# A change to a kernel

A Trainium2 kernel in raw Bass. Each change is traced through the code before it is run; then its result is given, and at the end why.

## The inputs

From the reference program:

~~~python
kernel_name = 'mk_cond_resid_d2_seqx_r8_608aa7'
~~~

The reference program's inputs, by name, type and shape:

~~~text
x: float32 [32, 32, 512]
itok_B_2_6: int32 [32]
itok_B_8_3872: int32 [32]
L0_cond_W_gate: float32 [1376, 512]
L0_cond_W_up: float32 [1376, 512]
L0_cond_W_down: float32 [512, 1376]
L0_cond_A_gate: float32 [1, 16, 16, 512]
L0_cond_B_gate: float32 [1, 16, 1376, 16]
L0_cond_A_up: float32 [1, 16, 16, 512]
L0_cond_B_up: float32 [1, 16, 1376, 16]
L0_cond_A_down: float32 [1, 16, 16, 1376]
L0_cond_B_down: float32 [1, 16, 512, 16]
L1_cond_log_dt: float32 [32]
L1_cond_C: float32 [32, 64, 2]
L1_cond_log_A_real: float32 [32, 64]
L1_cond_A_imag: float32 [32, 64]
L1_cond_D: float32 [32]
~~~

## The kernel

This version passes the check below. Parts that the changes do not touch are left out, as marked.

~~~python
import math
from contextlib import ExitStack
import numpy as np
import concourse.bass as bass
from concourse import mybir
from concourse.alu_op_type import AluOpType as ALU
F32 = mybir.dt.float32
F32R = mybir.dt.float32r
I32 = mybir.dt.int32
ACT = mybir.ActivationFunctionType
P = 128
NB, NN, H, F = 32, 32, 512, 1376
WARM = 4
WD_FIRST = 3
RANK, NAD = 16, 16
LORA_SCALE = 0.5
FC = -(-F // P)
KC = H // P
GB = P // RANK
NG = NB // GB
GT = GB * NN
TOK = NB * NN
HT = TOK // 2
NPART = (FC + 1) // 2
MODES = 64
LA, LJ = 16, 32
PAD = P
QN = 4
NQ = 4
SBUF0 = 16512
C_J, C_PHE, C_PHU, C_PHV, C_RANK, C_BLOCK, C_POS = 0, 32, 34, 36, 38, 39, 47
NCONST = C_POS + KC
# ... lines 33 to 37 left out
PI_IN = 3.1415925
ROUND = 1.5 * 2.0 ** 23
def constants():
    c = np.zeros((P, NCONST), np.float32)
    p = np.arange(P)
    imag = p // MODES
    c[:, C_J:C_J + LJ] = np.arange(LJ)
    for col, turns in ((C_PHE, (0.25, 0.0)), (C_PHU, (0.25, 0.5)), (C_PHV, (0.0, 0.25))):
        c[:, col] = np.array(turns)[imag]
        c[:, col + 1] = np.array(turns)[imag] * 2.0 * math.pi
    c[:, C_RANK] = p % RANK
    c[:, C_BLOCK:C_BLOCK + GB] = LORA_SCALE * (p[:, None] // RANK == np.arange(GB))
    c[:, C_POS:C_POS + KC] = (P - 1 - p[:, None]) + P * np.arange(KC)
    return c
def program(nc, x_t, x_rev, w_gu, w_d, a_gu, a_d, b_gu, b_d, idx_row, ints, params, skip, consts, out):
    ctx = ExitStack()
    with ctx:
        def sem(name):
            return ctx.enter_context(nc.semaphore(name))
        def at(name, kib, shape, dt=F32):
            return nc.alloc_sbuf_tensor_at(name, shape, dt, offset=SBUF0 + int(kib * 1024))
        ctx.enter_context(nc.sbuf_tensor("slab", [P, (205 * 1024) // 4], F32))
        b_raw = at("b_raw", 0, [P, NPART, NG, 2 * 2 * P])
        x_raw = at("x_raw", 16, [P, KC, TOK])
        agu_raw = at("agu_raw", 32, [P, NB, 2 * KC * RANK])
# ... lines 63 to 66 left out
        b_hi = [at(f"b_hi{s}", 56 - 8 * s, [P, NG, 2 * P], F32R) for s in range(2)]
        b_lo = [at(f"b_lo{s}", 60 - 8 * s, [P, NG, 2 * P], F32R) for s in range(2)]
        w_hi = [at(f"w_hi{s}", 64 + 8 * s, [P, 2 * KC, P], F32R) for s in range(2)]
        w_lo = [at(f"w_lo{s}", 68 + 8 * s, [P, 2 * KC, P], F32R) for s in range(2)]
        w_raw = [at(f"w_raw{s}", 80 + 4 * s, [P, 2 * KC, P]) for s in range(2)]
# ... lines 72 to 78 left out
        t_mask = at("t_mask", 88, [P, 2, TOK])
        silu = [at(f"silu{s}", 88 + 4 * s, [P, TOK]) for s in range(2)]
# ... lines 81 to 84 left out
        hid = at("hid", 102, [P, 2, FC * HT])
        agu_hi = [at(f"agu_hi{g}", 102 + 8 * g, [P, 2 * KC, P], F32R) for g in range(NG)]
        agu_lo = [at(f"agu_lo{g}", 106 + 8 * g, [P, 2 * KC, P], F32R) for g in range(NG)]
# ... lines 88 to 98 left out
        t_hi = at("t_hi", 178, [P, 2, TOK], F32R)
        t_lo = at("t_lo", 186, [P, 2, TOK], F32R)
        x_res = at("x_res", 178, [P, KC, TOK])
        sm = at("sm", 194, [P, 40, NN])
        wd_hi = [at(f"wd_hi{s}", 194 + 4 * s, [P, H], F32R) for s in range(2)]
        wd_lo = [at(f"wd_lo{s}", 196 + 4 * s, [P, H], F32R) for s in range(2)]
        cst = at("cst", 202, [P, NCONST])
        ints_sb = at("ints_sb", 202.25, [P, NB + NG], I32)
        idx_sb = at("idx_sb", 202.5, [1, NB], I32)
        skip_sb = at("skip_sb", 202.75, [1, NN])
        rows_f = at("rows_f", 203, [P, NG])
        rows = at("rows", 203.125, [P, NPART + 1, NG], I32)
        mask = at("mask", 203.25, [P, KC, NB])
        lens_f = at("lens_f", 203.75, [P, NB])
        zeros = at("zeros", 204, [NN, PAD])
        junk = at("junk", 204.5, [NN, 1])
        ang_g = at("ang_g", 48, [P, 2 * NN * LA])
        turn_g = at("turn_g", 52, [P, 2 * NN * LA])
        warm = at("warm", 56, [P, HT])
        amp_g = at("amp_g", 199, [P, NN * LA])
        banks = ctx.enter_context(nc.psum_tensor("banks", [P, 8, HT], F32))
        k_pad = nc.dram_tensor("k_pad", (NN, PAD + H), F32, kind="Internal").ap()
        d_small = sem("d_small")
        d_idx = sem("d_idx")
        d_x = [sem(f"d_x{k}") for k in range(KC)]
        d_w = [sem(f"d_w{s}") for s in range(2)]
        d_agu = [sem(f"d_agu{g}") for g in range(NG)]
        d_b = sem("d_b")
        d_ad = sem("d_ad")
        d_bd = sem("d_bd")
# ... lines 129 to 136 left out
        warm_used = sem("warm_used")
        xh_done = sem("xh_done")
        xl_done = sem("xl_done")
        aguh_done = sem("aguh_done")
        agul_done = sem("agul_done")
        la_done = sem("la_done")
        tm_done = sem("tm_done")
        th_done = sem("th_done")
        tl_done = sem("tl_done")
        wh_done = sem("wh_done")
        wl_done = sem("wl_done")
        bh_done = sem("bh_done")
        bl_done = sem("bl_done")
        w_used = sem("w_used")
        gu_done = sem("gu_done")
        silu_done = sem("silu_done")
        hid_done = sem("hid_done")
# ... lines 154 to 183 left out
        s_e = sem("s_e")
        block = ctx.enter_context(nc.Block())
        def spread(ap, dims):
            return bass.AP(tensor=ap.tensor, offset=ap.offset, ap=[list(ap.ap[0])] + dims)
        names = ("are dt x_ k_ r_ p_ s_ ai cr ci ar th r1 ra ea tnh sh sn em cm zre zim den rden "
# ... lines 189 to 194 left out
        def small(name, width=1):
            return sm[:, slot[name]:slot[name] + width, :].rearrange("p a b -> p (a b)")
        def c_col(i):
            return cst[:, i:i + 1]
        @block.sync
        def _(sp):
            def load_toeplitz(q, turn_):
                first = k_pad[0:1, 0:1]
                src = bass.AP(tensor=first.tensor, offset=(turn_ * NQ + q) * QN * (PAD + H) + PAD - (P - 1),
                              ap=[[1, P], [PAD + H, QN], [1, H]])
                sp.dma_start(toep[q][:], src).then_inc(d_t[q], 16)
            sp.dma_start(x_raw[:, 0, :], x_t[:, 0, :]).then_inc(d_x[0], 16)
            sp.dma_start(w_raw[0][:], w_gu[0]).then_inc(d_w[0], 16)
            sp.dma_start(idx_sb[:], idx_row).then_inc(d_idx, 16)
            for k in range(1, KC):
                sp.dma_start(x_raw[:, k, :], x_t[:, k, :]).then_inc(d_x[k], 16)
            sp.dma_start(ints_sb[:], ints).then_inc(d_small, 16)
            sp.dma_start(cst[:], consts).then_inc(d_small, 16)
            sp.dma_start(sm[:, 0:5, :].rearrange("p a b -> p (a b)"), params).then_inc(d_small, 16)
            sp.dma_start(skip_sb[:], skip).then_inc(d_small, 16)
            sp.wait_ge(d_idx, 16)
            for g in range(NG):
# ... lines 217 to 219 left out
                for i, ad in enumerate(ads):
                    sp.dma_start(agu_raw[:, g * GB + i:g * GB + i + 1, :],
                                 a_gu[bass.ds(ad, 1), :, :].rearrange("o p c -> p o c")).then_inc(d_agu[g], 16)
                if g == 0:
                    sp.dma_start(w_raw[1][:], w_gu[1]).then_inc(d_w[1], 16)
            def load_w(j, s):
                sp.wait_ge(wh_done, j - 1)
                sp.wait_ge(wl_done, j - 1)
                sp.dma_start(w_raw[s][:], w_gu[bass.ds(j, 1)].rearrange("o p c f -> p (o c) f")).then_inc(d_w[s], 16)
            with sp.Fori(0, 3) as i:
                load_w(2 * i + 2, 0)
                load_w(2 * i + 3, 1)
            load_w(8, 0)
            sp.wait_ge(bh_done, 6)
            sp.wait_ge(bl_done, 6)
            with sp.Fori(0, NG) as g:
                _, ads = nc.values_load_multi_w_load_instructions(
                    idx_sb[0:1, bass.ds(g * GB, GB)], engines=[mybir.EngineType.SP], min_val=0, max_val=NAD - 1,
                    skip_runtime_bounds_check_because="an adaptor's index")
                for i, ad in enumerate(ads):
                    sp.dma_start(ad_raw[:, bass.ds(g * GB + i, 1), :],
                                 a_d[bass.ds(ad, 1), :, :].rearrange("o p c -> p o c")).then_inc(d_ad, 16)
            load_w(9, 1)
            load_w(10, 0)
            sp.wait_ge(bh_done, FC)
            sp.wait_ge(bl_done, FC)
            sp.wait_ge(gu_done, FC - 1)
            sp.dma_start(wd_raw[:, 0:WD_FIRST, :], w_d[:, 0:WD_FIRST, :]).then_inc(d_wd[0], 16)
            sp.dma_start(wd_raw[:, WD_FIRST:FC, :], w_d[:, WD_FIRST:FC, :]).then_inc(d_wd[1], 16)
            sp.wait_ge(gu_done, FC)
            sp.dma_start(x_res[:], x_rev).then_inc(d_xres, 16)
            sp.wait_ge(zeros_ready, 1)
# ... lines 252 to 267 left out
        def _(pool):
            chain = [0]
            def link(ins):
                chain[0] += 1
                ins.then_inc(pool_chain, 1)
                pool.wait_ge(pool_chain, chain[0])
            def gather_part(part):
                for g in range(NG):
                    nc.gpsimd.indirect_dma_start(
                        out=b_raw[:, part, g, :], out_offset=None, in_=b_gu,
                        in_offset=bass.IndirectOffsetOnAxis(ap=rows[:, part, g:g + 1], axis=0)).then_inc(d_b, 16)
            def split_w(j, s):
                pool.wait_ge(wh_done, j + 1)
                if not (isinstance(j, int) and j < 2):
                    pool.wait_ge(w_used, j - 1)
                nc.gpsimd.tensor_tensor(w_lo[s][:], w_raw[s][:], w_hi[s][:].bitcast(F32),
                                        ALU.subtract).then_inc(wl_done, 1)
            pool.wait_ge(idx_ready, 1)
            gather_part(0)
            def split_agu(g):
                pool.wait_ge(aguh_done, g + 1)
                nc.gpsimd.tensor_tensor(
                    agu_lo[g][:].rearrange("p c (b r) -> p c b r", r=RANK),
                    agu_raw[:, g * GB:(g + 1) * GB, :].rearrange("p b (c r) -> p c b r", r=RANK),
                    agu_hi[g][:].bitcast(F32).rearrange("p c (b r) -> p c b r", r=RANK),
                    ALU.subtract).then_inc(agul_done, 1)
            split_agu(0)
            split_agu(1)
            pool.wait_ge(s_rates, 1)
            nc.gpsimd.tensor_tensor(
                amp[:].rearrange("p (h j) -> p h j", j=LJ), spread(small("ar"), [[1, NN], [0, LJ]]),
                spread(cst[:, C_J:C_J + LJ], [[0, NN], [1, LJ]]), ALU.mult).then_inc(s_ampin, 1)
            nc.gpsimd.tensor_tensor(
                amp_g[:].rearrange("p (h a) -> p h a", a=LA), spread(small("ar32"), [[1, NN], [0, LA]]),
                spread(cst[:, C_J:C_J + LA], [[0, NN], [1, LA]]), ALU.mult).then_inc(s_ampin, 1)
            split_agu(2)
            split_w(1, 1)
            split_agu(3)
            pool.wait_ge(s_amp, 1)
            pool.wait_ge(s_sin, 1)
            nc.gpsimd.tensor_tensor(ssm_e[:].rearrange("p h j -> p (h j)"), turn[:], amp[:],
                                    ALU.mult).then_inc(s_e, 1)
            pool.wait_ge(s_amp, 2)
            pool.wait_ge(s_sin, 2)
            pool.wait_ge(s_cs, 1)
            u_, v_ = turn_g[:, 0:NN * LA], turn_g[:, NN * LA:2 * NN * LA]
            weight = {n: spread(small(n), [[1, NN], [0, LA]]) for n in ("sre", "sim")}
            ha = "p (h a) -> p h a"
            link(nc.gpsimd.tensor_tensor(u_, u_, amp_g[:], ALU.mult))
            link(nc.gpsimd.tensor_tensor(v_, v_, amp_g[:], ALU.mult))
            link(nc.gpsimd.tensor_tensor(u_.rearrange(ha, a=LA), u_.rearrange(ha, a=LA), weight["sre"], ALU.mult))
            link(nc.gpsimd.tensor_tensor(v_.rearrange(ha, a=LA), v_.rearrange(ha, a=LA), weight["sim"], ALU.mult))
            nc.gpsimd.tensor_tensor(ssm_g[:].rearrange("p h a -> p (h a)"), u_, v_, ALU.subtract).then_inc(s_e, 1)
            pool.wait_ge(d_b, 64)
            gather_part(1)
            pool.wait_ge(d_b, 128)
            pool.wait_ge(xh_done, KC)
            pool.wait_ge(xl_done, KC)
            gather_part(2)
            split_w(2, 0)
            split_w(3, 1)
            for part in range(3, NPART):
                pool.wait_ge(d_b, 64 * part)
                gather_part(part)
                split_w(2 * part - 2, 0)
                split_w(2 * part - 1, 1)
            split_w(10, 0)
            def split_wd(u, j, s):
                pool.wait_ge(wdh_done, u + 1)
                if isinstance(u, int) and u < 2:
                    pool.wait_ge(s_e, 2)
                else:
                    pool.wait_ge(down_used, u - 1)
                nc.gpsimd.tensor_tensor(wd_lo[s][:], wd_raw[:, bass.ds(j, 1), :].rearrange("p o c -> p (o c)"), wd_hi[s][:].bitcast(F32),
                                        ALU.subtract).then_inc(wdl_done, 1)
            split_wd(0, 0, 0)
            pool.wait_ge(gu_done, FC)
            for g in range(NG):
                nc.gpsimd.indirect_dma_start(
                    out=bd_raw[:, g, :], out_offset=None, in_=b_d,
                    in_offset=bass.IndirectOffsetOnAxis(ap=rows[:, NPART, g:g + 1], axis=0)).then_inc(d_bd, 16)
            split_wd(1, 1, 1)
            split_wd(2, 2, 0)
            for g in range(NG):
                pool.wait_ge(bdh_done, g + 1)
                nc.gpsimd.tensor_tensor(bd_lo[:, g, :], bd_raw[:, g, :], bd_hi[:, g, :].bitcast(F32),
                                        ALU.subtract).then_inc(bdl_done, 1)
                split_wd(3 + g, 3 + g, (3 + g) % 2)
            with pool.Fori(0, 2) as i:
# ... lines 357 to 363 left out
        def _(act):
            act.wait_ge(zeros_ready, 1)
            nc.scalar.activation(junk[:], zeros[:, 0:1], ACT.Exp)
            def split_w(j, s):
                if isinstance(j, int):
                    act.wait_ge(d_w[s], 16 * (j // 2 + 1))
                if not (isinstance(j, int) and j < 2):
                    act.wait_ge(w_used, j - 1)
                nc.scalar.copy(w_hi[s][:], w_raw[s][:]).then_inc(wh_done, 1)
            def split_b(pair, s):
                act.wait_ge(d_b, 64 * (pair + 1))
                if not (isinstance(pair, int) and pair == 0):
                    act.wait_ge(gu_done, 2 * pair + s - 1)
                nc.scalar.copy(b_hi[s][:], b_raw[:, bass.ds(pair, 1), :, s * 2 * P:(s + 1) * 2 * P].rearrange(
                    "p o g c -> p (o g) c")).then_inc(bh_done, 1)
            def make_silu(j, s):
                act.wait_ge(gu_done, j + 1)
                if not (isinstance(j, int) and j < 2):
                    act.wait_ge(hid_done, j - 1)
                nc.scalar.activation(silu[s][:], banks[:, 4 * s:4 * s + 2, :].rearrange("p h t -> p (h t)"),
                                     ACT.Silu).then_inc(silu_done, 1)
            def split_x(k):
                act.wait_ge(d_x[k], 16)
                nc.scalar.copy(x_hi[:, k, :], x_raw[:, k, :]).then_inc(xh_done, 1)
            def split_agu(g):
                act.wait_ge(d_agu[g], 16 * GB)
                nc.scalar.copy(agu_hi[g][:].rearrange("p c (b r) -> p c b r", r=RANK),
                               agu_raw[:, g * GB:(g + 1) * GB, :].rearrange("p b (c r) -> p c b r", r=RANK),
                               ).then_inc(aguh_done, 1)
            split_x(0)
            split_w(0, 0)
            for k in range(1, KC):
                split_x(k)
            split_agu(0)
            split_agu(1)
            act.wait_ge(s_rates, 1)
            nc.scalar.activation(small("ea"), small("ar"), ACT.Exp).then_inc(s_exp1, 1)
            nc.scalar.activation(small("tnh"), small("ar"), ACT.Tanh, scale=0.5).then_inc(s_exp1, 1)
            split_w(1, 1)
            split_agu(2)
            act.wait_ge(s_ampin, 2)
            nc.scalar.activation(amp[:], amp[:], ACT.Exp).then_inc(s_amp, 1)
            nc.scalar.activation(amp_g[:], amp_g[:], ACT.Exp).then_inc(s_amp, 1)
            split_agu(3)
            nc.scalar.activation(small("sh"), small("r1"), ACT.Sin, scale=0.5).then_inc(s_exp1, 1)
            nc.scalar.activation(small("sn"), small("r1"), ACT.Sin).then_inc(s_exp1, 1)
            act.wait_ge(s_ang, 1)
            nc.scalar.activation(turn[:], ang[:], ACT.Sin).then_inc(s_sin, 1)
            act.wait_ge(s_ang, 2)
            nc.scalar.activation(turn_g[:], ang_g[:], ACT.Sin).then_inc(s_sin, 1)
            for i in range(4):
                act.wait_ge(tm_done, i + 1)
                hb = slice((i // 2) * HT, (i // 2 + 1) * HT)
                nc.scalar.copy(t_hi[:, i % 2, hb], t_mask[:, i % 2, hb]).then_inc(th_done, 1)
            act.wait_ge(warm_used, 1)
            split_b(0, 0)
            act.wait_ge(s_e, 2)
            split_b(0, 1)
            split_w(2, 0)
            make_silu(0, 0)
            split_b(1, 0)
            make_silu(1, 1)
            split_w(3, 1)
            split_b(1, 1)
            make_silu(2, 0)
            with act.Fori(0, 3) as i:
                act.wait_ge(d_w[0], 16 * (i + 3))
                split_w(2 * i + 4, 0)
                split_b(i + 2, 0)
                make_silu(2 * i + 3, 1)
                act.wait_ge(d_w[1], 16 * (i + 3))
                split_w(2 * i + 5, 1)
                split_b(i + 2, 1)
                make_silu(2 * i + 4, 0)
            split_w(10, 0)
            split_b(5, 0)
            make_silu(9, 1)
            def split_wd(u, j, s):
                if isinstance(u, int) and u in (0, WD_FIRST):
                    act.wait_ge(d_wd[u // WD_FIRST], 16)
                if isinstance(u, int) and u < 2:
                    act.wait_ge(s_e, 2)
                else:
                    act.wait_ge(down_used, u - 1)
                nc.scalar.copy(wd_hi[s][:], wd_raw[:, bass.ds(j, 1), :].rearrange("p o c -> p (o c)")).then_inc(wdh_done, 1)
            def split_ad(j, s):
                if isinstance(j, int) and j < 2:
                    act.wait_ge(d_ad, 16 * NB)
                    act.wait_ge(bl_done, 8)
                    act.wait_ge(bh_done, 8)
                else:
                    act.wait_ge(down_used, j - 1)
                nc.scalar.copy(ad_hi[s][:].rearrange("p (b r) -> p b r", r=RANK),
                               ad_raw[:, :, bass.ds(j * RANK, RANK)]).then_inc(adh_done, 1)
            def split_ha(j, s):
                if isinstance(j, int) and j == 0:
                    act.wait_ge(w_used, 10)
                elif isinstance(j, int) and j == 1:
                    act.wait_ge(gu_done, FC)
                else:
                    act.wait_ge(down_used, j - 1)
                act.wait_ge(hid_done, j + 1)
                nc.scalar.copy(ha_hi[s][:], hid[:, :, bass.ds(j * HT, HT)]).then_inc(hh_done, 1)
            def split_a(j, s):
                split_ad(j, s)
                split_ha(j, s)
                split_wd(j, j, s)
# ... lines 471 to 473 left out
            split_a(2, 0)
            act.wait_ge(d_bd, 16 * NG)
            for g in range(NG):
                nc.scalar.copy(bd_hi[:, g, :], bd_raw[:, g, :]).then_inc(bdh_done, 1)
                split_a(3 + g, (3 + g) % 2)
            with act.Fori(0, 2) as i:
                split_a(2 * i + 7, 1)
                split_a(2 * i + 8, 0)
            def split_b_unit(j, s):
                if isinstance(j, int) and j < 2:
                    act.wait_ge(w_used, FC)
                else:
                    act.wait_ge(down_used, j + 10)
                nc.scalar.copy(hb_hi[s][:], hid[:, 1, bass.ds(j * HT, HT)]).then_inc(hh_done, 1)
            split_b_unit(0, 0)
            split_wd(FC, 0, 1)
            act.wait_ge(tdm_done, 1)
            nc.scalar.copy(td_hi[:], td_mask[:]).then_inc(tdh_done, 1)
            split_b_unit(1, 1)
            split_wd(FC + 1, 1, 0)
# ... lines 494 to 509 left out
        def _(dve):
            v = nc.vector
            chain = [0]
            def link(ins):
                chain[0] += 1
                ins.then_inc(dve_chain, 1)
                dve.wait_ge(dve_chain, chain[0])
            def split_x(k):
                dve.wait_ge(xh_done, k + 1)
                v.tensor_tensor(x_lo[:, k, :], x_raw[:, k, :], x_hi[:, k, :].bitcast(F32),
                                ALU.subtract).then_inc(xl_done, 1)
            v.memset(zeros[:], 0.0).then_inc(zeros_ready, 1)
            v.memset(warm[:], 0.0).then_inc(warm_ready, 1)
            split_x(0)
            dve.wait_ge(wh_done, 1)
            v.tensor_tensor(w_lo[0][:], w_raw[0][:], w_hi[0][:].bitcast(F32), ALU.subtract).then_inc(wl_done, 1)
            for k in range(1, KC):
                split_x(k)
            dve.wait_ge(d_small, 64)
            link(v.tensor_scalar(rows_f[:], ints_sb[:, NB:NB + NG], float(RANK), c_col(C_RANK), ALU.mult, ALU.add))
            for part in range(NPART):
                link(v.tensor_scalar(rows[:, part, :], rows_f[:], float(part * NAD * RANK), None, ALU.add))
            v.tensor_copy(rows[:, NPART, :], rows_f[:]).then_inc(idx_ready, 1)
            link(v.tensor_copy(lens_f[:], ints_sb[:, 0:NB]))
            link(v.tensor_tensor(mask[:], spread(lens_f[:], [[0, KC], [1, NB]]),
                                 spread(cst[:, C_POS:C_POS + KC], [[1, KC], [0, NB]]), ALU.is_gt))
            xx, kk, rr, pp, ee = (small(n, 2) for n in ("ldt", "k0", "r0", "p0", "e0"))
            link(v.tensor_scalar(kk, xx, LOG2E, ROUND, ALU.mult, ALU.add))
            link(v.tensor_scalar(kk, kk, ROUND, -126.0, ALU.subtract, ALU.max))
            link(v.tensor_scalar(kk, kk, 127.0, None, ALU.min))
            link(v.scalar_tensor_tensor(rr, kk, -LN2_HI, xx, ALU.mult, ALU.add))
            link(v.scalar_tensor_tensor(rr, kk, -LN2_LO, rr, ALU.mult, ALU.add))
            link(v.tensor_scalar(pp, rr, 1.0 / math.factorial(7), None, ALU.mult))
            for n in range(6, 0, -1):
                link(v.scalar_tensor_tensor(pp, pp, 1.0 / math.factorial(n), rr, ALU.add, ALU.mult))
            link(v.tensor_scalar(ee.bitcast(I32), kk, 127.0, 2.0 ** 23, ALU.add, ALU.mult))
            link(v.scalar_tensor_tensor(small("dt", 2), pp, 1.0, ee, ALU.add, ALU.mult))
            def reduce_turns(r, x, k, turns=None):
                if turns is None:
                    link(v.tensor_scalar(k, x, INV_2PI, ROUND, ALU.mult, ALU.add))
                    link(v.tensor_scalar(k, k, ROUND, None, ALU.subtract))
                else:
                    link(v.tensor_scalar(k, x, INV_2PI, turns, ALU.mult, ALU.add))
                    link(v.tensor_scalar(k, k, ROUND, ROUND, ALU.add, ALU.subtract))
                link(v.scalar_tensor_tensor(r, k, -PI2_1, x, ALU.mult, ALU.add))
                link(v.scalar_tensor_tensor(r, k, -PI2_2, r, ALU.mult, ALU.add))
# ... lines 556 to 559 left out
            reduce_turns(s("r1"), s("th"), s("hk"))
            link(v.tensor_scalar(s("ra"), s("r1"), float(LJ), None, ALU.mult))
            v.tensor_scalar(s("r1"), s("r1"), PI_IN, -PI_IN, ALU.min, ALU.max).then_inc(s_rates, 1)
            dve.wait_ge(s_rates, 1)
            reduce_turns(s("ra"), s("ra"), s("hk"))
            def phase(seg, col):
                link(v.tensor_scalar(seg, seg, c_col(col), PI_IN, ALU.add, ALU.min))
            link(v.tensor_tensor(ang[:].rearrange("p (h j) -> p h j", j=LJ), spread(s("r1"), [[1, NN], [0, LJ]]),
                                 spread(cst[:, C_J:C_J + LJ], [[0, NN], [1, LJ]]), ALU.mult))
            reduce_turns(ang[:], ang[:], turn[:], c_col(C_PHE))
            phase(ang[:], C_PHE + 1)
            v.tensor_scalar(ang[:], ang[:], -PI_IN, None, ALU.max).then_inc(s_ang, 1)
            block_mask = spread(cst[:, C_BLOCK:C_BLOCK + GB], [[0, HT // GB], [1, GB]])
            def mask_t(i):
                half, gu = i // 2, i % 2
                hb = slice(half * HT, (half + 1) * HT)
                dve.wait_ge(la_done, 2 * (half + 1))
                v.tensor_tensor(t_mask[:, gu, hb].rearrange("p (n b) -> p n b", b=GB),
                                banks[:, 4 + 2 * gu + half, :].rearrange("p (n b) -> p n b", b=GB),
                                block_mask, ALU.mult).then_inc(tm_done, 1)
                dve.wait_ge(th_done, i + 1)
                v.tensor_tensor(t_lo[:, gu, hb], t_mask[:, gu, hb], t_hi[:, gu, hb].bitcast(F32),
                                ALU.subtract).then_inc(tl_done, 1)
            g_len = NN * LA
            for part in range(2):
                link(v.tensor_tensor(ang_g[:, part * g_len:(part + 1) * g_len].rearrange("p (h a) -> p h a", a=LA),
                                     spread(s("ra"), [[1, NN], [0, LA]]),
                                     spread(cst[:, C_J:C_J + LA], [[0, NN], [1, LA]]), ALU.mult))
            for part, col in ((0, C_PHU), (1, C_PHV)):
                seg = slice(part * g_len, (part + 1) * g_len)
                reduce_turns(ang_g[:, seg], ang_g[:, seg], turn_g[:, seg], c_col(col))
                phase(ang_g[:, seg], col + 1)
            v.tensor_scalar(ang_g[:], ang_g[:], -PI_IN, None, ALU.max).then_inc(s_ang, 1)
            mask_t(0)
            mask_t(1)
            dve.wait_ge(s_exp1, 4)
            link(v.scalar_tensor_tensor(s("em"), s("ea"), 1.0, s("tnh"), ALU.add, ALU.mult))
            link(v.scalar_tensor_tensor(s("cm"), s("sh"), -2.0, s("sh"), ALU.mult, ALU.mult))
            link(v.tensor_tensor(s("zre"), s("ea"), s("cm"), ALU.mult))
            link(v.tensor_tensor(s("zre"), s("zre"), s("em"), ALU.add))
            link(v.tensor_tensor(s("zim"), s("ea"), s("sn"), ALU.mult))
            link(v.tensor_tensor(s("q1"), s("are"), s("are"), ALU.mult))
            link(v.tensor_tensor(s("den"), s("ai"), s("ai"), ALU.mult))
            link(v.tensor_tensor(s("den"), s("den"), s("q1"), ALU.add))
            link(v.reciprocal(s("rden"), s("den")))
            link(v.tensor_tensor(s("q1"), s("zim"), s("ai"), ALU.mult))
            link(v.tensor_tensor(s("q2"), s("zre"), s("are"), ALU.mult))
            link(v.tensor_tensor(s("q1"), s("q1"), s("q2"), ALU.subtract))
            link(v.tensor_tensor(s("q3"), s("zim"), s("are"), ALU.mult))
            link(v.tensor_tensor(s("q4"), s("zre"), s("ai"), ALU.mult))
            link(v.tensor_tensor(s("q3"), s("q3"), s("q4"), ALU.add))
            link(v.scalar_tensor_tensor(s("q1"), s("q1"), 2.0, s("rden"), ALU.mult, ALU.mult))
            link(v.scalar_tensor_tensor(s("q3"), s("q3"), -2.0, s("rden"), ALU.mult, ALU.mult))
            link(v.tensor_tensor(s("sre"), s("cr"), s("q1"), ALU.mult))
            link(v.tensor_tensor(s("q2"), s("ci"), s("q3"), ALU.mult))
            link(v.tensor_tensor(s("sre"), s("sre"), s("q2"), ALU.subtract))
            link(v.tensor_tensor(s("sim"), s("cr"), s("q3"), ALU.mult))
            link(v.tensor_tensor(s("q4"), s("ci"), s("q1"), ALU.mult))
            v.tensor_tensor(s("sim"), s("sim"), s("q4"), ALU.add).then_inc(s_cs, 1)
            mask_t(2)
            mask_t(3)
            def split_b(pair, s_):
                dve.wait_ge(bh_done, 2 * pair + s_ + 1)
                if not (isinstance(pair, int) and pair == 0):
                    dve.wait_ge(gu_done, 2 * pair + s_ - 1)
                v.tensor_tensor(b_lo[s_][:], b_raw[:, bass.ds(pair, 1), :, s_ * 2 * P:(s_ + 1) * 2 * P].rearrange(
                    "p o g c -> p (o g) c"), b_hi[s_][:].bitcast(F32), ALU.subtract).then_inc(bl_done, 1)
            split_b(0, 0)
            split_b(0, 1)
            def make_hid(j, s_):
                dve.wait_ge(silu_done, j + 1)
                v.tensor_tensor(hid[:, :, bass.ds(j * HT, HT)], silu[s_][:].rearrange("p (h t) -> p h t", h=2),
                                banks[:, 4 * s_ + 2:4 * s_ + 4, :], ALU.mult).then_inc(hid_done, 1)
            make_hid(0, 0)
            dve.wait_ge(s_e, 2)
            with dve.Fori(0, 4) as i:
                split_b(i + 1, 0)
                make_hid(2 * i + 1, 1)
                split_b(i + 1, 1)
                make_hid(2 * i + 2, 0)
            split_b(5, 0)
            make_hid(9, 1)
            def split_ad(j, s_):
                dve.wait_ge(adh_done, j + 1)
                if not (isinstance(j, int) and j < 2):
                    dve.wait_ge(down_used, j - 1)
                v.tensor_tensor(ad_lo[s_][:].rearrange("p (b r) -> p b r", r=RANK), ad_raw[:, :, bass.ds(j * RANK, RANK)],
                                ad_hi[s_][:].bitcast(F32).rearrange("p (b r) -> p b r", r=RANK),
                                ALU.subtract).then_inc(adl_done, 1)
            def split_ha(j, s_):
                dve.wait_ge(hh_done, j + 1)
                v.tensor_tensor(ha_lo[s_][:], hid[:, :, bass.ds(j * HT, HT)], ha_hi[s_][:].bitcast(F32),
                                ALU.subtract).then_inc(hl_done, 1)
            def split_a(j, s_):
                split_ad(j, s_)
                split_ha(j, s_)
            split_a(0, 0)
            make_hid(10, 0)
            dve.wait_ge(k_mm, 1)
            link(v.tensor_copy(k_sb[:].rearrange("a h j -> a (h j)"),
                               banks[0:LA, 6:8, :].rearrange("p h t -> p (h t)")))
            v.tensor_tensor(k_sb[0:1, :, 0:1], k_sb[0:1, :, 0:1], skip_sb[:].rearrange("p (h o) -> p h o", o=1),
                            ALU.add).then_inc(k_ready, 1)
            with dve.Fori(0, 5) as i:
                split_a(2 * i + 1, 1)
                split_a(2 * i + 2, 0)
            def split_hb(j, s_):
                dve.wait_ge(hh_done, FC + j + 1)
                v.tensor_tensor(hb_lo[s_][:], hid[:, 1, bass.ds(j * HT, HT)], hb_hi[s_][:].bitcast(F32),
                                ALU.subtract).then_inc(hl_done, 1)
            def residual(half, c, bank):
                dve.wait_ge(y_done, half * KC + c + 1)
                ins = v.tensor_tensor(
                    x1[:, :, c, half * 2 * GB:(half + 1) * 2 * GB].rearrange("p n (g b) -> p g n b", b=GB),
                    banks[:, bank, :].rearrange("p (g n b) -> p g n b", n=NN, b=GB),
                    x_res[:, c, half * HT:(half + 1) * HT].rearrange("p (g n b) -> p g n b", n=NN, b=GB), ALU.add)
                ins.then_inc(x1_done if half else bank_free, 1)
            split_hb(0, 0)
            dve.wait_ge(td_done, 1)
            v.tensor_tensor(td_mask[:].rearrange("p (n b) -> p n b", b=GB),
                            banks[:, 4:6, :].rearrange("p h (n b) -> p (h n) b", b=GB),
                            spread(cst[:, C_BLOCK:C_BLOCK + GB], [[0, TOK // GB], [1, GB]]),
                            ALU.mult).then_inc(tdm_done, 1)
            split_hb(1, 1)
            dve.wait_ge(tdh_done, 1)
            v.tensor_tensor(td_lo[:], td_mask[:], td_hi[:].bitcast(F32), ALU.subtract).then_inc(tdl_done, 1)
            dve.wait_ge(d_xres, 16)
            for c in range(KC):
                split_hb(2 + c, c % 2)
# ... lines 689 to 695 left out
            with dve.Fori(0, 2) as it:
                for q in range(NQ):
                    dve.wait_ge(conv_done, NQ * it + q + 1)
                    n0 = bass.ds(NQ * QN * it + QN * q, QN)
                    tmp = conv_tmp[q % 2]
                    v.tensor_tensor(tmp[:], banks[:, q, :].rearrange("p (n c) -> p n c", n=QN),
                                    spread(mask[:], [[0, QN], [1, KC * NB]]), ALU.mult).then_inc(bank_free, 1)
                    dve.wait_ge(bank_free, KC + NQ * it + q + 1)
                    x1n = x1[:, n0, :, :].rearrange("p n c b -> p n (c b)")
                    v.tensor_tensor(x1n, x1n, tmp[:], ALU.add).then_inc(out_ready, 1)
        @block.tensor
        def _(pe):
            mm = nc.tensor.matmul
            def three(dst, st_hi, st_lo, mv_hi, mv_lo, start, stop):
                mm(dst, st_hi, mv_hi, start=start, stop=False)
                mm(dst, st_hi, mv_lo, start=False, stop=False)
                return mm(dst, st_lo, mv_hi, start=False, stop=stop)
            def dense(s, half, gu):
                for k in range(KC):
                    c = gu * KC + k
                    hb = slice(half * HT, (half + 1) * HT)
                    last = three(banks[:, 4 * s + 2 * gu + half, :], w_hi[s][:, c, :], w_lo[s][:, c, :],
                                 x_hi[:, k, hb], x_lo[:, k, hb], k == 0, False)
                return last
            def lora(s):
                for half in range(2):
                    for gu in range(2):
                        for gg in range(2):
                            g = 2 * half + gg
                            last = three(banks[:, 4 * s + 2 * gu + half, gg * GT:(gg + 1) * GT],
                                         b_hi[s][:, g, gu * P:(gu + 1) * P], b_lo[s][:, g, gu * P:(gu + 1) * P],
                                         t_hi[:, gu, g * GT:(g + 1) * GT], t_lo[:, gu, g * GT:(g + 1) * GT],
                                         False, gg == 1)
                last.then_inc(gu_done, 1)
            pe.wait_ge(warm_ready, 1)
            for _ in range(WARM):
                last = mm(banks[:, 7, :], warm[:, 0:P], warm[:], start=True, stop=True)
            last.then_inc(warm_used, 1)
            pe.wait_ge(wh_done, 1)
            pe.wait_ge(wl_done, 1)
            for k in range(KC):
                pe.wait_ge(xh_done, k + 1)
                pe.wait_ge(xl_done, k + 1)
                for half in range(2):
                    for gu in range(2):
# ... lines 741 to 745 left out
            for g in range(NG):
                pe.wait_ge(aguh_done, g + 1)
                pe.wait_ge(agul_done, g + 1)
                for gu in range(2):
                    for k in range(KC):
                        c = gu * KC + k
                        last = three(banks[:, 4 + 2 * gu + g // 2, (g % 2) * GT:(g % 2 + 1) * GT],
                                     agu_hi[g][:, c, :], agu_lo[g][:, c, :], x_hi[:, k, g * GT:(g + 1) * GT],
                                     x_lo[:, k, g * GT:(g + 1) * GT], k == 0, k == KC - 1)
                last.then_inc(la_done, 1)
            pe.wait_ge(wh_done, 2)
            pe.wait_ge(wl_done, 2)
            for half in range(2):
                for gu in range(2):
                    pe.wait_ge(tm_done, 2 * half + gu + 1)
                    last = dense(1, half, gu)
            last.then_inc(w_used, 1)
            pe.wait_ge(th_done, 4)
            pe.wait_ge(tl_done, 4)
            for s in range(2):
                pe.wait_ge(bh_done, s + 1)
                pe.wait_ge(bl_done, s + 1)
                lora(s)
            def chunk(j, s):
                pe.wait_ge(wh_done, j + 1)
                pe.wait_ge(wl_done, j + 1)
                pe.wait_ge(hid_done, j - 1)
                for half in range(2):
                    for gu in range(2):
                        last = dense(s, half, gu)
                last.then_inc(w_used, 1)
                pe.wait_ge(bh_done, j + 1)
                pe.wait_ge(bl_done, j + 1)
                lora(s)
            with pe.Fori(0, 4) as i:
                chunk(2 * i + 2, 0)
                chunk(2 * i + 3, 1)
            chunk(10, 0)
            pe.wait_ge(s_e, 2)
            pe.wait_ge(hid_done, 10)
            for h in range(NN):
                col = (h % (NN // 2)) * LJ
# ... lines 788 to 790 left out
            def down(s, half_bank, order, mv_hi, mv_lo, s_w, start, waits=()):
                for n, c in enumerate(order):
                    if n < len(waits) and waits[n] is not None:
                        pe.wait_ge(*waits[n])
                    last = three(banks[:, half_bank + c, :], wd_hi[s_w][:, c * P:(c + 1) * P],
                                 wd_lo[s_w][:, c * P:(c + 1) * P], mv_hi, mv_lo, start, False)
                last.then_inc(down_used, 1)
# ... lines 798 to 821 left out
            def unit_b(j, s, first=False):
                pe.wait_ge(hh_done, FC + j + 1)
                pe.wait_ge(hl_done, FC + j + 1)
                pe.wait_ge(wdh_done, FC + j + 1)
                pe.wait_ge(wdl_done, FC + j + 1)
                waits = ((k_ready, 1), None, (tdm_done, 1)) if first else ()
                down(s, 4, (2, 3, 0, 1), hb_hi[s][:], hb_lo[s][:], 1 - s, first, waits)
            def lora_down(half):
                for c in range(KC):
                    for gg in range(2):
                        g = 2 * half + gg
                        if half == 0 and c == 0:
                            pe.wait_ge(bdh_done, NG)
                            pe.wait_ge(bdl_done, NG)
                        last = three(banks[:, 4 * half + c, gg * GT:(gg + 1) * GT], bd_hi[:, g, c * P:(c + 1) * P],
                                     bd_lo[:, g, c * P:(c + 1) * P], td_hi[:, g * GT:(g + 1) * GT],
                                     td_lo[:, g * GT:(g + 1) * GT], False, gg == 1)
                    last.then_inc(y_done, 1)
# ... lines 840 to 858 left out
def kernel(x, itok_B_2_6, itok_B_8_3872, L0_cond_W_gate, L0_cond_W_up, L0_cond_W_down, L0_cond_A_gate,
# ... lines 860 to 863 left out
    def pad_f(a, axis, size=FC * P):
        width = [(0, 0)] * a.ndim
        width[axis] = (0, size - a.shape[axis])
        return np.pad(a, width)
# ... lines 868 to 882 left out
    ints = np.concatenate([np.tile(np.asarray(itok_B_8_3872), (P, 1)),
                           np.repeat(idx.reshape(NG, GB).T, RANK, axis=0)], axis=1)
    c = np.asarray(L1_cond_C)
    rates = np.stack([np.tile(np.asarray(L1_cond_log_dt), (MODES, 1)), np.asarray(L1_cond_log_A_real).T,
# ... lines 887 to 891 left out
    for name, v in (("x_t", x_t), ("x_rev", x_t[::-1]), ("w_gu", w_gu), ("w_d", w_d), ("a_gu", a_gu), ("a_d", a_d), ("b_gu", b_gu),
# ... lines 893 to 896 left out
        args.append(nc.dram_tensor(name, v.shape, mybir.dt.from_np(v.dtype), kind="ExternalInput").ap())
    out = nc.dram_tensor("out", (P, NN, KC * NB), F32, kind="ExternalOutput").ap()
# ... lines 899 to 903 left out
~~~

## The check

Each version is built for the chip and then run in the instruction-level simulator with its race detector on. The run must end, and the outputs must be finite and agree with the reference within bounds. A version can fail by a data race, a semaphore race, a deadlock, NaN or inf, wrong values, a read of memory that it has not written, or a refusal by the build. The simulator fills memory that was never written with NaN and refuses most reads of bytes that still belong to an earlier tile.

## Change 1, to the kernel above

~~~diff
--- before.py
+++ after.py
@@ -112,8 +112,8 @@
         lens_f = at("lens_f", 203.75, [P, NB])
         zeros = at("zeros", 204, [NN, PAD])
         junk = at("junk", 204.5, [NN, 1])
-        ang_g = at("ang_g", 48, [P, 2 * NN * LA])
-        turn_g = at("turn_g", 52, [P, 2 * NN * LA])
+        ang_g = at("ang_g", 114, [P, 2 * NN * LA])
+        turn_g = at("turn_g", 118, [P, 2 * NN * LA])
         warm = at("warm", 56, [P, HT])
         amp_g = at("amp_g", 199, [P, NN * LA])
         banks = ctx.enter_context(nc.psum_tensor("banks", [P, 8, HT], F32))
@@ -282,17 +282,17 @@
                     pool.wait_ge(w_used, j - 1)
                 nc.gpsimd.tensor_tensor(w_lo[s][:], w_raw[s][:], w_hi[s][:].bitcast(F32),
                                         ALU.subtract).then_inc(wl_done, 1)
+            split_w(1, 1)
             pool.wait_ge(idx_ready, 1)
             gather_part(0)
-            def split_agu(g):
-                pool.wait_ge(aguh_done, g + 1)
-                nc.gpsimd.tensor_tensor(
-                    agu_lo[g][:].rearrange("p c (b r) -> p c b r", r=RANK),
-                    agu_raw[:, g * GB:(g + 1) * GB, :].rearrange("p b (c r) -> p c b r", r=RANK),
-                    agu_hi[g][:].bitcast(F32).rearrange("p c (b r) -> p c b r", r=RANK),
-                    ALU.subtract).then_inc(agul_done, 1)
-            split_agu(0)
-            split_agu(1)
+            pool.wait_ge(d_b, 64)
+            gather_part(1)
+            pool.wait_ge(d_b, 128)
+            pool.wait_ge(xh_done, KC)
+            pool.wait_ge(xl_done, KC)
+            split_w(2, 0)
+            gather_part(2)
+            split_w(3, 1)
             pool.wait_ge(s_rates, 1)
             nc.gpsimd.tensor_tensor(
                 amp[:].rearrange("p (h j) -> p h j", j=LJ), spread(small("ar"), [[1, NN], [0, LJ]]),
@@ -300,9 +300,6 @@
             nc.gpsimd.tensor_tensor(
                 amp_g[:].rearrange("p (h a) -> p h a", a=LA), spread(small("ar32"), [[1, NN], [0, LA]]),
                 spread(cst[:, C_J:C_J + LA], [[0, NN], [1, LA]]), ALU.mult).then_inc(s_ampin, 1)
-            split_agu(2)
-            split_w(1, 1)
-            split_agu(3)
             pool.wait_ge(s_amp, 1)
             pool.wait_ge(s_sin, 1)
             nc.gpsimd.tensor_tensor(ssm_e[:].rearrange("p h j -> p (h j)"), turn[:], amp[:],
@@ -318,14 +315,6 @@
             link(nc.gpsimd.tensor_tensor(u_.rearrange(ha, a=LA), u_.rearrange(ha, a=LA), weight["sre"], ALU.mult))
             link(nc.gpsimd.tensor_tensor(v_.rearrange(ha, a=LA), v_.rearrange(ha, a=LA), weight["sim"], ALU.mult))
             nc.gpsimd.tensor_tensor(ssm_g[:].rearrange("p h a -> p (h a)"), u_, v_, ALU.subtract).then_inc(s_e, 1)
-            pool.wait_ge(d_b, 64)
-            gather_part(1)
-            pool.wait_ge(d_b, 128)
-            pool.wait_ge(xh_done, KC)
-            pool.wait_ge(xl_done, KC)
-            gather_part(2)
-            split_w(2, 0)
-            split_w(3, 1)
             for part in range(3, NPART):
                 pool.wait_ge(d_b, 64 * part)
                 gather_part(part)
@@ -396,35 +385,34 @@
                 split_x(k)
             split_agu(0)
             split_agu(1)
+            split_w(1, 1)
+            split_agu(2)
+            split_agu(3)
+            for i in range(4):
+                act.wait_ge(tm_done, i + 1)
+                hb = slice((i // 2) * HT, (i // 2 + 1) * HT)
+                nc.scalar.copy(t_hi[:, i % 2, hb], t_mask[:, i % 2, hb]).then_inc(th_done, 1)
+            act.wait_ge(warm_used, 1)
+            split_b(0, 0)
+            split_b(0, 1)
+            split_w(2, 0)
+            make_silu(0, 0)
+            make_silu(1, 1)
+            split_w(3, 1)
+            split_b(1, 0)
+            split_b(1, 1)
             act.wait_ge(s_rates, 1)
             nc.scalar.activation(small("ea"), small("ar"), ACT.Exp).then_inc(s_exp1, 1)
             nc.scalar.activation(small("tnh"), small("ar"), ACT.Tanh, scale=0.5).then_inc(s_exp1, 1)
-            split_w(1, 1)
-            split_agu(2)
             act.wait_ge(s_ampin, 2)
             nc.scalar.activation(amp[:], amp[:], ACT.Exp).then_inc(s_amp, 1)
             nc.scalar.activation(amp_g[:], amp_g[:], ACT.Exp).then_inc(s_amp, 1)
-            split_agu(3)
             nc.scalar.activation(small("sh"), small("r1"), ACT.Sin, scale=0.5).then_inc(s_exp1, 1)
             nc.scalar.activation(small("sn"), small("r1"), ACT.Sin).then_inc(s_exp1, 1)
             act.wait_ge(s_ang, 1)
             nc.scalar.activation(turn[:], ang[:], ACT.Sin).then_inc(s_sin, 1)
             act.wait_ge(s_ang, 2)
             nc.scalar.activation(turn_g[:], ang_g[:], ACT.Sin).then_inc(s_sin, 1)
-            for i in range(4):
-                act.wait_ge(tm_done, i + 1)
-                hb = slice((i // 2) * HT, (i // 2 + 1) * HT)
-                nc.scalar.copy(t_hi[:, i % 2, hb], t_mask[:, i % 2, hb]).then_inc(th_done, 1)
-            act.wait_ge(warm_used, 1)
-            split_b(0, 0)
-            act.wait_ge(s_e, 2)
-            split_b(0, 1)
-            split_w(2, 0)
-            make_silu(0, 0)
-            split_b(1, 0)
-            make_silu(1, 1)
-            split_w(3, 1)
-            split_b(1, 1)
             make_silu(2, 0)
             with act.Fori(0, 3) as i:
                 act.wait_ge(d_w[0], 16 * (i + 3))
@@ -530,6 +518,44 @@
             for part in range(NPART):
                 link(v.tensor_scalar(rows[:, part, :], rows_f[:], float(part * NAD * RANK), None, ALU.add))
             v.tensor_copy(rows[:, NPART, :], rows_f[:]).then_inc(idx_ready, 1)
+            for g in range(NG):
+                dve.wait_ge(aguh_done, g + 1)
+                v.tensor_tensor(
+                    agu_lo[g][:].rearrange("p c (b r) -> p c b r", r=RANK),
+                    agu_raw[:, g * GB:(g + 1) * GB, :].rearrange("p b (c r) -> p c b r", r=RANK),
+                    agu_hi[g][:].bitcast(F32).rearrange("p c (b r) -> p c b r", r=RANK),
+                    ALU.subtract).then_inc(agul_done, 1)
+            block_mask = spread(cst[:, C_BLOCK:C_BLOCK + GB], [[0, HT // GB], [1, GB]])
+            def mask_t(i):
+                half, gu = i // 2, i % 2
+                hb = slice(half * HT, (half + 1) * HT)
+                dve.wait_ge(la_done, 2 * (half + 1))
+                v.tensor_tensor(t_mask[:, gu, hb].rearrange("p (n b) -> p n b", b=GB),
+                                banks[:, 4 + 2 * gu + half, :].rearrange("p (n b) -> p n b", b=GB),
+                                block_mask, ALU.mult).then_inc(tm_done, 1)
+                dve.wait_ge(th_done, i + 1)
+                v.tensor_tensor(t_lo[:, gu, hb], t_mask[:, gu, hb], t_hi[:, gu, hb].bitcast(F32),
+                                ALU.subtract).then_inc(tl_done, 1)
+            mask_t(0)
+            mask_t(1)
+            mask_t(2)
+            mask_t(3)
+            def split_b(pair, s_):
+                dve.wait_ge(bh_done, 2 * pair + s_ + 1)
+                if not (isinstance(pair, int) and pair == 0):
+                    dve.wait_ge(gu_done, 2 * pair + s_ - 1)
+                v.tensor_tensor(b_lo[s_][:], b_raw[:, bass.ds(pair, 1), :, s_ * 2 * P:(s_ + 1) * 2 * P].rearrange(
+                    "p o g c -> p (o g) c"), b_hi[s_][:].bitcast(F32), ALU.subtract).then_inc(bl_done, 1)
+            split_b(0, 0)
+            split_b(0, 1)
+            def make_hid(j, s_):
+                dve.wait_ge(silu_done, j + 1)
+                v.tensor_tensor(hid[:, :, bass.ds(j * HT, HT)], silu[s_][:].rearrange("p (h t) -> p h t", h=2),
+                                banks[:, 4 * s_ + 2:4 * s_ + 4, :], ALU.mult).then_inc(hid_done, 1)
+            make_hid(0, 0)
+            make_hid(1, 1)
+            split_b(1, 0)
+            split_b(1, 1)
             link(v.tensor_copy(lens_f[:], ints_sb[:, 0:NB]))
             link(v.tensor_tensor(mask[:], spread(lens_f[:], [[0, KC], [1, NB]]),
                                  spread(cst[:, C_POS:C_POS + KC], [[1, KC], [0, NB]]), ALU.is_gt))
@@ -569,17 +595,6 @@
             reduce_turns(ang[:], ang[:], turn[:], c_col(C_PHE))
             phase(ang[:], C_PHE + 1)
             v.tensor_scalar(ang[:], ang[:], -PI_IN, None, ALU.max).then_inc(s_ang, 1)
-            block_mask = spread(cst[:, C_BLOCK:C_BLOCK + GB], [[0, HT // GB], [1, GB]])
-            def mask_t(i):
-                half, gu = i // 2, i % 2
-                hb = slice(half * HT, (half + 1) * HT)
-                dve.wait_ge(la_done, 2 * (half + 1))
-                v.tensor_tensor(t_mask[:, gu, hb].rearrange("p (n b) -> p n b", b=GB),
-                                banks[:, 4 + 2 * gu + half, :].rearrange("p (n b) -> p n b", b=GB),
-                                block_mask, ALU.mult).then_inc(tm_done, 1)
-                dve.wait_ge(th_done, i + 1)
-                v.tensor_tensor(t_lo[:, gu, hb], t_mask[:, gu, hb], t_hi[:, gu, hb].bitcast(F32),
-                                ALU.subtract).then_inc(tl_done, 1)
             g_len = NN * LA
             for part in range(2):
                 link(v.tensor_tensor(ang_g[:, part * g_len:(part + 1) * g_len].rearrange("p (h a) -> p h a", a=LA),
@@ -590,8 +605,6 @@
                 reduce_turns(ang_g[:, seg], ang_g[:, seg], turn_g[:, seg], c_col(col))
                 phase(ang_g[:, seg], col + 1)
             v.tensor_scalar(ang_g[:], ang_g[:], -PI_IN, None, ALU.max).then_inc(s_ang, 1)
-            mask_t(0)
-            mask_t(1)
             dve.wait_ge(s_exp1, 4)
             link(v.scalar_tensor_tensor(s("em"), s("ea"), 1.0, s("tnh"), ALU.add, ALU.mult))
             link(v.scalar_tensor_tensor(s("cm"), s("sh"), -2.0, s("sh"), ALU.mult, ALU.mult))
@@ -616,27 +629,13 @@
             link(v.tensor_tensor(s("sim"), s("cr"), s("q3"), ALU.mult))
             link(v.tensor_tensor(s("q4"), s("ci"), s("q1"), ALU.mult))
             v.tensor_tensor(s("sim"), s("sim"), s("q4"), ALU.add).then_inc(s_cs, 1)
-            mask_t(2)
-            mask_t(3)
-            def split_b(pair, s_):
-                dve.wait_ge(bh_done, 2 * pair + s_ + 1)
-                if not (isinstance(pair, int) and pair == 0):
-                    dve.wait_ge(gu_done, 2 * pair + s_ - 1)
-                v.tensor_tensor(b_lo[s_][:], b_raw[:, bass.ds(pair, 1), :, s_ * 2 * P:(s_ + 1) * 2 * P].rearrange(
-                    "p o g c -> p (o g) c"), b_hi[s_][:].bitcast(F32), ALU.subtract).then_inc(bl_done, 1)
-            split_b(0, 0)
-            split_b(0, 1)
-            def make_hid(j, s_):
-                dve.wait_ge(silu_done, j + 1)
-                v.tensor_tensor(hid[:, :, bass.ds(j * HT, HT)], silu[s_][:].rearrange("p (h t) -> p h t", h=2),
-                                banks[:, 4 * s_ + 2:4 * s_ + 4, :], ALU.mult).then_inc(hid_done, 1)
-            make_hid(0, 0)
+            make_hid(2, 0)
             dve.wait_ge(s_e, 2)
-            with dve.Fori(0, 4) as i:
-                split_b(i + 1, 0)
-                make_hid(2 * i + 1, 1)
-                split_b(i + 1, 1)
-                make_hid(2 * i + 2, 0)
+            with dve.Fori(0, 3) as i:
+                split_b(i + 2, 0)
+                make_hid(2 * i + 3, 1)
+                split_b(i + 2, 1)
+                make_hid(2 * i + 4, 0)
             split_b(5, 0)
             make_hid(9, 1)
             def split_ad(j, s_):
~~~

### Trace

1. The hunks, in order.
 - Addresses: `ang_g` moves from 48 to 114 and `turn_g` from 52 to 118 (4 KiB each).
 - Pool start: `split_w(1, 1)` now precedes `pool.wait_ge(idx_ready, 1)`. Pool loses `split_agu`. `gather_part(1)`, `split_w(2, 0)`, `gather_part(2)` and `split_w(3, 1)` move ahead of `s_rates`.
 - Pool middle: the old places of those calls are removed, with their `d_b`, `xh_done` and `xl_done` waits travelling along.
 - ACT: the `t_hi` copies, `split_b(0..1)`, `split_w(2..3)` and silu 0 and 1 go before the SSM activations, and the `s_e` wait is dropped.
 - DVE: the `agu_lo` splits, `mask_t`, `split_b` of pairs 0 and 1 and hid 0 and 1 go before the SSM arithmetic. `make_hid(2, 0)` goes before the `s_e` wait, and the loop shrinks to 3 trips.

2. Does the new home of `ang_g` and `turn_g` clash? The range is 114..122. `agu_lo[1]` is 114..118 and `agu_hi[2]` is 118..122. PE reads both until `la_done` reaches 4. DVE writes `ang_g` and `turn_g` after `mask_t(2)`, which waits `la_done, 4`. In `hid`, plane 0 column j starts at 102 + 2j, so 114..122 is columns 6 to 9, and plane 1 starts at 124. Hid 0 to 2 touch 102..108 and 124..130. Hid 6 comes after `dve.wait_ge(s_e, 2)`, by which time Pool has finished with `turn_g`. Closed. The vacated 48..56 is `b_hi[1]` and `b_lo[1]`, so dropping ACT's `s_e` wait fits this move. The places of `ang`, `turn`, `amp` and `ssm_e` are left out and are not judged.

3. Does `gather_part(2)` overwrite live bytes? `b_raw` part p is at 8p KiB. Part 2 covers 16..24, the first half of `x_raw`, and Pool still waits `xh_done, KC` and `xl_done, KC` first. Parts 4 and 5 cover `agu_raw` at 32..48, whose low split is now on DVE. Pool has passed `s_rates` before these gathers. DVE raises `s_rates` after `mask_t(2)` waited `la_done, 4`, which PE raises only after `agul_done` 4. Closed.

4. Can the new order deadlock?
 - Pool's `split_w(2, 0)` wants `wh_done` 3 and `w_used` 1. ACT reaches that split after four `tm_done`, `warm_used` and `d_b` 64 and 64. DVE supplies `tm_done` after `la_done`, which needs only its own `agul_done`.
 - ACT's silu 0 and 1 need `gu_done` 1 and 2. PE gives them from `bh_done` 2 and `bl_done` 2, both early.
 - `split_b(1, 0)` needs `d_b` 128 and `gu_done` 1. Pool issues part 1 before `split_w(2, 0)`.
 - DVE then raises `s_rates`, ACT and Pool follow with `s_ampin`, `s_amp`, `s_exp1`, `s_ang`, `s_cs` and `s_e`, and none of these waits for hid 2.
 - `make_silu(2, 0)` needs `gu_done` 3 and `hid_done` 1, both available.
 No cycle appears in the printed lines.

5. Do the loop counts still match? DVE does hid 0, 1, 2, then trips 0, 1, 2 give 3 and 4, 5 and 6, 7 and 8, then hid 9. Splits of b are pairs 0 and 1, then 2, 3, 4, then `split_b(5, 0)`. The ACT loop is unchanged: silu 3 to 8. The PE loop is unchanged. Closed.

6. PSUM: mask 0 and mask 1 read banks 4 and 6 after `la_done` 2, while PE goes on with groups 2 and 3 in banks 5 and 7. Chunk 1 enters each bank after its `tm_done`. Chunk 2 writes banks 0 to 3 after `hid_done` 1, and the `silu_done` wait before that hid covers the ACT read. Closed.

7. Which increments can meet each value of `wl_done`? Value 1 is meant for DVE's `v.tensor_tensor(w_lo[0][:], ...).then_inc(wl_done, 1)`, value 2 for Pool's `split_w(1, 1)`. PE waits `pe.wait_ge(wl_done, 1)` before reading `w_lo[0]`, and SP's `load_w(2, 0)` waits `wl_done` 1 before it overwrites `w_raw[0]`. Two engines raise one semaphore and these waits ask for value 1, which either increment alone could give, so something must order the increments.

8. In the earlier version Pool passed `idx_ready` before its split. DVE raises `idx_ready` from an instruction behind the `w_lo[0]` split, with linked waits between, so DVE's increment came first. Now `split_w(1, 1)` is Pool's first instruction and its only wait is `pool.wait_ge(wh_done, 2)`; j = 1 skips `w_used`.

9. Does `wh_done` 2 imply that DVE's split is done? ACT raises it in its `split_w(1, 1)`, after `zeros_ready`, `d_x[k]`, `d_w[0]`, `d_agu[0]`, `d_agu[1]` and `d_w[1]`. `zeros_ready` is DVE's first memset, before its split. The loads come from SP, which to that point has waited only `d_idx` in the printed lines; 217 to 219 are left out and belong to reading the adaptor indices. ACT nowhere waits `xl_done` or `wl_done` before this. So nothing orders DVE's increment before Pool's.

10. Does another wait rescue it? PE's next wait on `xl_done, 1` covers DVE's `split_x(0)`, which precedes the `w_lo[0]` split, so k = 0 is not covered. The Trainium skill states that the engines run in parallel and synchronize only through semaphores. A slow DVE lets Pool take `wl_done` to 1; PE would then read an unfinished `w_lo[0]`, and SP could reload `w_raw[0]` under DVE's read. In usual timing DVE is first by a wide margin, as ACT still has three x splits and two agu loads to go, so values would likely come out right; the missing order is in the code on every schedule.

11. Do the other pairs have this fault? `agul_done` is now DVE alone. `bl_done`, `hid_done`, `bh_done` and `wh_done` each have one engine. From value 3 on, `wl_done` comes from Pool alone. For `d_b`, part 1 is issued after 64, part 2 after 128 and part 3 after 192, so those stay distinct.

12. Weighing: addresses, counts and dependencies of the reordering hold where printed. The fault is `wl_done`, where a wait for 1 can be met by either DVE or Pool. The data hazards on `w_lo[0]` and `w_raw[0]` follow from that same ambiguous wait and rank behind it. The forecast is a semaphore race reported at the early `wl_done` waits.

Verdict before the run: it fails with a semaphore race (chance of passing: 8 in 100).

### Result

The version failed with a semaphore race.

~~~text
SemaphoreRace: Pool (I-593) increments semaphore 137:wl_done from 1 to 2 and is not ordered after PE (I-1671)'s wait for it >= 1, which can be met by DVE (I-1187) (incremented it to 1) and also by this update: on hardware the wait may pass after either.
~~~

## Trying a fix

Steps 7 to 10 found this fault: I-593 is Pool's split_w(1, 1), I-1187 is DVE's w_lo[0] split, and I-1671 is PE's wait for wl_done >= 1. Pool's increment needs an order after DVE's; waiting for value 1 gives it and keeps the early place.

~~~diff
--- before.py
+++ after.py
@@ -283,4 +283,5 @@
                 nc.gpsimd.tensor_tensor(w_lo[s][:], w_raw[s][:], w_hi[s][:].bitcast(F32),
                                         ALU.subtract).then_inc(wl_done, 1)
+            pool.wait_ge(wl_done, 1)
             split_w(1, 1)
             pool.wait_ge(idx_ready, 1)
~~~

Before Pool's first increment only DVE can bring wl_done to 1, so the new wait orders Pool's update after DVE's and serves the PE and SP waits alike. DVE's split needs wh_done 1, its x split and nothing from Pool, so no cycle arises. All later wl_done updates are Pool's. The remaining risk is a second fault hidden by the first, chiefly a clash with the left-out addresses of ang, turn or amp. Chance of passing: 88 in 100.

The patched version passed the check.

The pass confirms that `pool.wait_ge(wl_done, 1)` closes the race and leaves no deadlock, and that the left-out addresses do not clash under the check; the patched version was not run on a chip. It cures the fault and keeps the reordering whole. It gives up only the possible overlap of Pool's first split with DVE's `w_lo[0]` split. Putting the split behind `pool.wait_ge(idx_ready, 1)` would order it too, but later.

## Why change 1 failed

The rule, from the message: an update that could meet a wait meant for another must be ordered behind the update that the wait counts, or after the wait itself. Before the change `idx_ready`, which DVE raises behind its `w_lo[0]` split, gave Pool that order.

The hazard is real in the code: if Pool came first, PE could read an unfinished `w_lo[0]`. ACT has much work before `wh_done` 2, so on a chip it is likely rare; not run.

The trace in hindsight. Step 4 slips in two details. It lists `s_ang` and `s_cs` among what ACT and Pool follow with, but DVE raises both. It also says that `la_done` needs only DVE's `agul_done`, but PE waits for ACT's `aguh_done` too. ACT raises all four `aguh_done` before it waits for any `tm_done`, so the finding of no cycle stands. Step 2 is loose where it says that PE reads both ranges until `la_done` reaches 4: the reads of `agu_lo[1]` end with value 2 and those of `agu_hi[2]` with value 3, so the wait for 4 covers both. Steps 7 to 9 decided the case and hold, and step 10 showed that no other wait of PE covers k = 0. The message bears out the two writers and PE's wait; SP's `load_w(2, 0)`, also named in step 7, is not in it.

Step 2 left the places of `ang`, `turn`, `amp` and `ssm_e` open, and step 9 noted unseen lines in SP's index reading. The patched version keeps those addresses and the whole reordering, so the check accepts them together; no run tested the move of `ang_g` and `turn_g` alone. The trace named no independent second fault, and none appeared.

To carry over. When an instruction that raises a semaphore is moved earlier in an engine's queue, list every engine that increments that semaphore, and check whether a wait it leaves behind was what ordered its increment after another engine's. If so, order it again after that other increment, or after each wait that counts it.
